# A change to a kernel

A Trainium2 kernel in raw Bass. Each change is traced through the code before it is run; then its result is given, and at the end why.

## The inputs

From the reference program:

~~~python
kernel_name = 'mk_gnn_preln_d4_gnn_r32_57c94d'
~~~

The reference program's inputs, by name, type and shape:

~~~text
x: float32 [3125, 64]
src: int32 [50000]
dst: int32 [50000]
edge_attr_16: float32 [50000, 16]
edge_attr_3: float32 [50000, 3]
edge_weight: float32 [50000]
L0_gnn_We: float32 [16, 64]
L0_gnn_be: float32 [64]
L0_gnn_W1: float32 [64, 64]
L0_gnn_b1: float32 [64]
L0_gnn_W2: float32 [64, 64]
L0_gnn_b2: float32 [64]
L2_gnn_W_node: float32 [3, 64, 64]
L2_gnn_W_e1: float32 [3, 3, 64]
L2_gnn_b_e1: float32 [3, 64]
L2_gnn_W_e2: float32 [3, 64, 64]
L2_gnn_b_e2: float32 [3, 64]
L2_gnn_Wa1: float32 [3, 131, 64]
L2_gnn_ba1: float32 [3, 64]
L2_gnn_Wa2: float32 [3, 64, 1]
L2_gnn_ba2: float32 [3, 1]
L2_gnn_bias: float32 [3, 64]
L2_gnn_ln_g: float32 [3, 64]
L2_gnn_ln_b: float32 [3, 64]
L3_gnn_W: float32 [64, 128]
L3_gnn_bn_gamma: float32 [64]
L3_gnn_bn_beta: float32 [64]
L3_gnn_bn_mean: float32 [64]
L3_gnn_bn_var: float32 [64]
~~~

## The kernel

This version passes the check below. Parts that the changes do not touch are left out, as marked.

~~~python
from contextlib import ExitStack
import concourse.bass as bass
from concourse import mybir
F32 = mybir.dt.float32
BF16 = mybir.dt.bfloat16
F16 = mybir.dt.float16
I16 = mybir.dt.int16
I32 = mybir.dt.int32
ALU = mybir.AluOpType
ACT = mybir.ActivationFunctionType
AX_X = mybir.AxisListType.X
N, E, D = 3125, 50000, 64
LO, HI = 125, 25
EP, EJ = 125, 400
DA, DB = 16, 3
T = 416
K = 4
U = 8
CH = 4
UC = U // CH
CT = K * UC
BODY = K * U
NB = T // BODY
assert NB * BODY == T and T >= E // 128 + HI
R = 4
STEPS, ALPHA = 10, 0.1
LAYERS = 3
LN_EPS = 1e-5
C = 24
C_ATT3, C_ONE, C_W, C_KEY, C_OTHER = DA, DA + DB, DA + DB + 1, DA + DB + 2, DA + DB + 3
C2, C2_KEY, C2_OTHER = 4, 0, 1
# ... lines 32 to 37 stand in the diff
BINS = HI * CG
PER2 = 11
PER_U = (5, 6)
PER_BODY = PER2 * U // 2
STEPS_D = NB * PER_BODY
TABLE_W = 576
assert STEPS_D >= T - 1 + BINS - HI and STEPS_D <= TABLE_W and HI - (CG - 1) * CB == 1
EV = 2
EO = 4
DB0 = 6
NR = 8
GROUPS = (3, 3, 3, 3, 2, 3)
NG = len(GROUPS)
GROUP_AT = [NR + sum(GROUPS[:g]) for g in range(NG)]
assert NR + sum(GROUPS) == HI and GROUPS[-1] * CW <= HI * D
LATE_G = min(g for g in range(NG) if GROUP_AT[g] + GROUPS[g] > (CG - 2) * CB)
TURN_BANK = (6, 7, 5)
assert NR <= (CG - 2) * CB
GR, GC, GP = 4, EJ // 4, 32
CHUNKS = [4] + [8] * 12
CHUNK_AT = [sum(CHUNKS[:c]) for c in range(len(CHUNKS))]
NC_ = len(CHUNKS)
CR = max(CHUNKS)
assert sum(CHUNKS) == GC and GR * CHUNKS[0] == 2 * SG and CR * GR == 2 * 2 * SG
JR = 8
EP_L0, EP_L2, EP_L3 = 0, 1, 1 + LAYERS
AB, AP, MW = 7, 68, 96
assert (AB - 1) * AP + MW <= 512 and 4 * AB >= HI and AP > D
ACC_LAST = (HI - 1) // AB * 512 + (HI - 1) % AB * AP
QB = 4
NQ = -(-HI // QB)
def gnn_kernel(nc, x, src, dst, edge_attr_16, edge_attr_3, edge_weight,
               We, be, W1, b1, W2, b2,
               W_node, W_e1, b_e1, W_e2, b_e2, Wa1, ba1, Wa2, ba2, bias2, ln_g, ln_b,
               W3, bn_gamma, bn_beta, bn_mean, bn_var, out):
    with ExitStack() as ctx:
        def sb(name, shape, dt=F32):
# ... lines 75 to 81 stand in the diff
        table2 = nc.dram_tensor("table2", [N, 2 * D], F32).ap()
        pair_rows = nc.dram_tensor("pair_rows", [GR, GC, EP], F16).ap()
        dst_rows = nc.dram_tensor("dst_rows", [GR, GC, EP], F16).ap()
        steps_of = nc.dram_tensor("steps_of", [3, BINS + 1], F32).ap()
        starts = nc.dram_tensor("starts", [2, HI], F32).ap()
        iota_row = sb("iota_row", [128, 128])
        iota_row_b = sb("iota_row_b", [128, 128], BF16)
        iota_col_h = sb("iota_col_h", [128, CW], F16)
        iota_p = sb("iota_p", [128, 1])
        ident = sb("ident", [128, 128])
        ident_b = sb("ident_b", [128, 128], BF16)
        p32 = sb("p32", [128, 1])
        g_of = sb("g_of", [128, 1])
        ones_b = sb("ones_b", [128, EJ], BF16)
        zeros = sb("zeros", [128, CW])
        zeros_b = sb("zeros_b", [128, 512], BF16)
        acc_at = sb("acc_at", [1, 2, T], I32)
        tab_at = sb("tab_at", [1, 2, T], I32)
# ... lines 100 to 106 stand in the diff
        hs, hs2, fs, t1, t2 = (nodes[0:LO, i, :].rearrange("p (h d) -> p h d", h=HI) for i in range(5))
        spare = nodes[:].rearrange("p i c -> p (i c)")
        src_one = spare[0:EP, 0:EJ * HI // 2].bitcast(BF16).rearrange("p (j s) -> p j s", j=EJ)
        spare_at = EJ * HI // 2
        prod = spare[0:EP, spare_at:spare_at + GR * CR * HI].rearrange("p (j s) -> p j s", s=HI)
        spare_at += GR * CR * HI
        junk = spare[0:EP, spare_at:spare_at + JR * 63].bitcast(F16).rearrange("p (k e) -> p k e", k=JR)[:, :, 0:EP]
        spare_at += JR * 63
        turned_keys = spare[0:GC, spare_at:spare_at + GR * EP].bitcast(F16).rearrange("p (s c) -> p s c", s=2)
        spare_at += GR * EP
        iota_d, iota_g, same_d, earlier_g = (spare[:, spare_at + 128 * i:spare_at + 128 * (i + 1)] for i in range(4))
        assert spare_at + 4 * 128 <= 5 * HI * D
        mean = sb("mean", [LO, HI])
        var = sb("var", [LO, HI])
        rstd = sb("rstd", [LO, HI])
        deg = sb("deg", [LO, 2, HI])
        inv_deg = sb("inv_deg", [LO, 2, HI])
        keep = sb("keep", [LO, HI])
        last_in = sb("last_in", [LO, HI])
        wl0 = sb("wl0", [K * C, K, D])
        w1s = sb("w1s", [128, D])
        w2s = sb("w2s", [128, D])
        b1c = sb("b1c", [128, 1])
        b2r = sb("b2r", [LO, D])
        wz = sb("wz", [K * C, K, D])
        wt = sb("wt", [K * C, K // 2, 2 * D])
        we2 = sb("we2", [128, 2 * D])
        wn = sb("wn", [128, D])
        wnT = sb("wnT", [D, 2, D])
        wa1 = sb("wa1", [D, 2, D])
        wcat = sb("wcat", [128, 3 * D])
        wa2r = sb("wa2r", [128, D])
        ba2c = sb("ba2c", [128, 1])
        be2r = sb("be2r", [LO, D])
        biasr = sb("biasr", [LO, D])
        lngr = sb("lngr", [LO, D])
        lnbr = sb("lnbr", [LO, D])
        floors = sb("floors", [LO, LAYERS])
        floor = sb("floor", [LO, 1])
        w3s = sb("w3s", [D, 2 * D])
        bnc = sb("bnc", [D, 2])
        bnr = sb("bnr", [LO, 4, D])
        w3d = sb("w3d", [D, 2, 2, D])
        w3T = sb("w3T", [128, 2 * D])
        WORDS = 35700
        arena = sb("arena", [128, WORDS])
        used = [0]
        def carve(shape, dt=F32):
            n = 1
            for d in shape[1:]:
                n *= d
            w = -(-n // 2) if dt in (BF16, F16) else n
            assert used[0] + w <= WORDS, (used[0], w)
            a = arena[0:shape[0], used[0]:used[0] + w]
            used[0] += w
            if dt != F32:
                a = a.bitcast(dt)[:, 0:n]
            if len(shape) > 2:
                names = "abcd"[:len(shape) - 1]
                a = a.rearrange(f"p ({' '.join(names)}) -> p {' '.join(names)}",
                                **{x: d for x, d in zip(names, shape[1:])})
            return a
        TABLES = 4 * TABLE_W + BINS + 1
        KEEP_FROM = WORDS - TABLES - HI * (CG * CB)
        used[0] = KEEP_FROM
        assert KEEP_FROM % 4 == 0 and TABLE_W % 4 == 0 and PER_BODY % 4 == 0
        bank_of = carve([1, TABLE_W], I32)
        need = carve([1, TABLE_W], I32)
        tile_of = carve([1, TABLE_W], I32)
        key_of = carve([1, TABLE_W], I32)
        bin_end = carve([1, BINS], I32)
        used[0] = WORDS - HI * (CG * CB)
        deg_parts = carve([128, HI, CG * CB])
        used[0] = 0
        key = carve([EP, 2, EJ])
        lo = carve([EP, 2, EJ])
        hi = carve([EP, 2, EJ])
        ta = carve([EP, 2, EJ])
        pair = carve([EP, EJ])
# ... lines 186 to 192 stand in the diff
        bin_end_f = carve([1, BINS])
        tables_from = used[0]
        begun = carve([128, 2, TABLE_W])
        bin_of = carve([1, TABLE_W])
        turn_of = carve([1, TABLE_W])
        used[0] = tables_from
        earlier = carve([128, HI, GC + 1])
        looked = carve([128, 2, HI, CR])
        dst_in = carve([128, 2, CR * EP], F16)
        tri = carve([EP, EP], F16)
        d_before = carve([HI, 128])
        all_d = carve([HI, 128])
        here = carve([128, HI])
        total = carve([128, HI])
        below = carve([128, HI])
        tiles = carve([128, HI])
        col_sums = carve([128, 2, HI])
        ends = carve([128, 2, HI])
        one_each = carve([128, HI])
        row_end = carve([128, 1])
        row_end_128 = carve([128, 1])
        row_tiles = carve([128, 1])
        start_of = carve([128, HI])
        d_start = carve([128, 1])
        base = carve([128, 2, HI])
        bin_from = carve([HI, CG])
        bin_to = carve([HI, CG])
        bin_steps = carve([HI, CG])
        bin_incl = carve([HI, CG])
        last_tile = carve([HI, 1])
        step_of_bin = carve([HI, 3, CG])
        zero = carve([1, 1])
        wgt = carve([EP, EJ])
        at3 = carve([EP, EJ, DB])
        key_i = carve([EP, 2, EJ], I32)
        pair_in = carve([EP, 2, GR, CR * EP], F16)
        dst_oneT = carve([128, 2, CR * EP])
        fill = carve([128, T // 8, C])
        fill2 = carve([128, T // 4, C2])
        at16 = carve([EP, EJ, DA])
        dst_one = carve([EP, 2, GC, GP], BF16)
        assert used[0] <= KEEP_FROM, (used[0], KEEP_FROM)
        used[0] = 0
        pay = carve([128, CH, CT, C])
        pay2 = carve([128, CH, CT, C2])
        rows = carve([128, U, K, 2 * D])
        oh = carve([128, R, K, 128])
        payT = carve([K * C, R, 128])
        s1 = carve([128, R, 2, K, D])
        msg = carve([128, R, K, MW])
        dense_from = used[0]
        all_rows = carve([128, T, C])
        rows_to = used[0]
# ... lines 246 to 251 left out
        lo_col = carve([128, T])
        src_blk = carve([128, T])
        src_all = carve([128, T])
        w_left = carve([128, 3, T])
        w_parts = carve([128, T, 3], BF16)
        rel_key = carve([128, CG, T])
# ... lines 258 to 284 left out
        def projected_bank(q, side, width):
            return ps[0:LO, q % 3 * 2 + side, 0:QB // 2 * width].rearrange("p (j c) -> p j c", c=width)
        def projected(q, first, last, width):
# ... lines 288 to 290 left out
            return ps[0:LO, q % 3 * 2:q % 3 * 2 + 2, 0:QB // 2 * width].rearrange("p i (j c) -> p j i c", c=width)[:, :, :, first:last]
# ... lines 292 to 320 left out
        def payT0(v_):
            return ps[0:K * C, 4 + v_ % 2, K * D:K * D + 128]
        def payT_ps(bank):
            return ps[0:K * C, bank, 0:128]
# ... lines 325 to 353 left out
        gathered = [sem(f"gathered{u}") for u in range(U)]
# ... lines 355 to 404 left out
        staged = sem("staged")
        scattered = [sem("scattered0"), sem("scattered1")]
# ... lines 407 to 429 left out
        for k in range(K):
            block_loads += [(wl0[C * k:C * k + DA, k, :], We), (wl0[C * k + C_ONE:C * k + C_ONE + 1, k, :], be.unsqueeze(0))]
        def layer_loads(l):
# ... lines 433 to 437 left out
            for k in range(K):
                q, f = k // 2, (k % 2) * D
                r, o = C * k + C_ATT3, C * k + C_ONE
                a += [(wz[r:r + DB, k, :], Wa1[l, 2 * D:2 * D + DB]), (wz[o:o + 1, k, :], ba1[l].unsqueeze(0)),
                      (wt[r:r + DB, q, f:f + D], W_e1[l]), (wt[o:o + 1, q, f:f + D], b_e1[l].unsqueeze(0))]
# ... lines 443 to 447 left out
        def hold(eng, semaphore, value):
            eng.wait_ge(semaphore, value)
            eng.sem_inc(held, 1)
# ... lines 451 to 460 left out
        def fours(eng, tables):
            held_values = {}
            def fetch(i, u):
                lo_, hi_ = first_step(u) // 4, (first_step(u) + PER_U[u % 2] - 1) // 4
                for q in range(lo_, hi_ + 1):
                    if u == 0 or q > (first_step(u) - 1) // 4:
                        for name, (table_, lowest, highest) in tables.items():
                            values = load_values(eng, table_[0:1, bass.ds(i * PER_BODY + 4 * q, 4)], lowest, highest)
# ... lines 469 to 483 left out
        def _(sp):
            sp.dma_start(key_i[:, 1, :], dst.rearrange("(p j) -> p j", p=EP)).then_inc(loaded0, 16)
            sp.dma_start(key_i[:, 0, :], src.rearrange("(p j) -> p j", p=EP)).then_inc(loaded0, 16)
            for to, frm in loads:
                sp.dma_start(to, frm).then_inc(loaded, 16)
            sp.dma_start(wgt, edge_weight.rearrange("(p j) -> p j", p=EP)).then_inc(at_loaded, 16)
# ... lines 490 to 507 left out
            by_part = rows_dst.rearrange("(p t) c -> p t c", p=128)
            for i in range(8):
                n = T // 8
                sp.dma_start(by_part[:, i * n:(i + 1) * n, :], fill).then_inc(filled, 16)
            sp.dma_start(at16, edge_attr_16.rearrange("(p j) c -> p j c", p=EP)).then_inc(at16_loaded, 16)
            sp.dma_start(at3, edge_attr_3.rearrange("(p j) c -> p j c", p=EP)).then_inc(at_loaded, 16)
# ... lines 514 to 520 left out
            for i in range(4):
                n = T // 4
# ... lines 523 to 550 left out
                    sp.dma_start(to[p], frm[p]).then_inc(table_in, 16)
            def stream(ep, frm, to):
                view = frm.rearrange("(p t) c -> p t c", p=128)
                with sp.Fori(0, NB) as i:
                    m = ep * NB + i
                    for c in range(CH):
                        sp.wait_ge(slots_free, m * U + (c + 1) * UC)
                        sp.dma_start(to[:, c, :, :], view[:, bass.ds(i * BODY + c * CT, CT), :]).then_inc(pay_in[c], 16)
            table_sb = table.rearrange("(p h) d -> p h d", p=LO)
            table2_sb = table2.rearrange("(p h) d -> p h d", p=LO)
            write_table(table_sb, hs[:], EP_L0)
            for h in range(2):
                sp.wait_ge(scattered[h], 16 * SG * G2)
            sp.wait_ge(blk_ready, 1)
            quarter = T // 4
            for i in range(4):
                ts = slice(i * quarter, (i + 1) * quarter)
                sp.dma_start(all_rows[:, ts, :], by_part[:, ts, :]).then_inc(all_in, 16)
            stream(EP_L0, rows_dst, pay)
            sp.wait_ge(acc_done, 1)
            for g in range(EO):
                sp.wait_ge(ev_out[g], 16 * (1 + len(range(g, BINS, EO))))
            for c in range(CG - 1):
                sp.dma_start(kept[:, c], dense[c, :, 0:NR, :]).then_inc(kept_in, 16)
            sp.dma_start(kept_last, dense[CG - 1, :, :, 0:LO]).then_inc(kept_in, 16)
            sp.wait_ge(layer1_start, 1)
            with sp.Fori(0, STEPS) as s:
                with sp.Fori(0, CG - 1) as c:
                    for g in range(NG):
                        sp.wait_ge(slot_used, (s * (CG - 1) + c) * NG + (g + 1))
                        if g == NG - 1:
                            sp.wait_ge(last_slot_free, 1)
                        sp.dma_start(slots[g], dense[bass.ds(c, 1), :, GROUP_AT[g]:GROUP_AT[g] + GROUPS[g], :].rearrange(
                            "o p b w -> (o p) b w")).then_inc(slot_in[g], 16)
            for l in range(LAYERS):
                sp.wait_ge(acc_done, l + EP_L2)
                for to, frm in layer_loads(l):
                    sp.dma_start(to, frm).then_inc(layer_w, 16)
                sp.wait_ge(layer_w_free, l + 1)
                for to, frm in norm_loads(l):
                    sp.dma_start(to, frm).then_inc(norm_w, 16)
                write_projected(table2_sb, tab2, l + 1)
                stream(l + EP_L2, rows_dst, pay)
            write_projected(table_sb, t1[:], LAYERS + 1)
            for h in range(2):
                sp.wait_ge(scattered[h], 2 * 16 * SG * G2)
            stream(EP_L3, rows_src, pay2)
            sp.wait_ge(node_ready, EP_L3 + 2)
            sp.dma_start(out.rearrange("(p h) d -> p h d", p=LO), xs[:]).then_inc(out_done, 16)
            sp.wait_ge(out_done, 16)
        @block.gpsimd
        def _(pool):
            nc.gpsimd.iota(iota_row[:], [[1, 128]], base=0, channel_multiplier=0, allow_small_or_imprecise_dtypes=True)
            nc.gpsimd.iota(iota_p[:], [[0, 1]], base=0, channel_multiplier=1, allow_small_or_imprecise_dtypes=True)
# ... lines 605 to 610 stand in the diff
            nc.gpsimd.memset(zero[:], 0.0)
            nc.gpsimd.memset(bin_col[:], 0.0)
            pool.drain()
            pool.sem_inc(consts, 1)
            nc.gpsimd.memset(stage[:, :, :, 0:C_ONE], 0.0)
            nc.gpsimd.memset(stage[:, :, :, C_ONE:C_ONE + 1], 1.0)
            nc.gpsimd.memset(stage[:, :, :, C_ONE + 1:C], 0.0)
            nc.gpsimd.memset(wl0[:], 0.0)
            nc.gpsimd.memset(wz[:], 0.0)
            nc.gpsimd.memset(wt[:], 0.0)
            nc.gpsimd.memset(we2[:], 0.0)
            nc.gpsimd.memset(floors[:, 0:LAYERS - 1], 0.0)
            nc.gpsimd.memset(floors[:, LAYERS - 1:LAYERS], -3.0e38)
            nc.gpsimd.memset(fill[:, :, 0:C_KEY], 0.0)
            nc.gpsimd.memset(fill[:, :, C_KEY:C_KEY + 1], -1.0)
            nc.gpsimd.memset(fill[:, :, C_KEY + 1:C], 0.0)
            nc.gpsimd.memset(fill2[:, :, C2_KEY:C2_KEY + 1], -1.0)
            nc.gpsimd.memset(fill2[:, :, C2_KEY + 1:C2], 0.0)
            pool.drain()
            pool.sem_inc(consts, 1)
            def scatter(n, to, copies, places, width, other=None):
                def prepare(i, h, wait):
                    js = bass.ds((i * 2 + h) * SG, SG)
                    if wait:
# ... lines 635 to 651 stand in the diff
                        send(h, range(SG // 2))
                        if h == 0:
                            prepare(i, 1, not first)
                        elif not last:
                            prepare(i + 1, 0, True)
                        send(h, range(SG // 2, SG))
                prepare(0, 0, n > 0)
                two_groups(0, n == 0, False)
                with pool.Fori(1, G2 - 1) as i:
                    two_groups(i, False, False)
                two_groups(G2 - 1, False, True)
            def scatter_dst():
                for q in range(2 * G2):
                    h, j0 = q % 2, q * SG
# ... lines 666 to 673 stand in the diff
                with pool.Fori(0, NB) as i:
                    m = ep * NB + i
                    for c in range(CH):
                        pool.wait_ge(pay_in[c], 16 * (m + 1))
# ... lines 678 to 683 stand in the diff
                                    bass.IndirectOffsetOnAxis(ap=p[:, c, j, c_other:c_other + 1].bitcast(I32), axis=0)).then_inc(gathered[u], 16)
            pool.wait_ge(filled, 16 * 8)
            scatter_dst()
            gather(EP_L0, pay, C_OTHER, table, D)
            pool.wait_ge(src_filled, 16 * 4)
            pool.wait_ge(made_rows, 1)
            pool.wait_ge(placed, 2 * NC_)
            scatter(1, rows_src, [(C2_KEY, None, lo_src[:]), (C2_OTHER, None, dst_f[:])], pos_src[:], C2, C2_OTHER)
            for l in range(LAYERS):
                gather(l + EP_L2, pay, C_OTHER, table2, 2 * D)
            gather(EP_L3, pay2, C2_OTHER, table, D)
        @block.vector
        def _(v):
            done = [0]
            def link(ins):
                done[0] += 1
                ins.then_inc(dve_step, 1)
                v.wait_ge(dve_step, done[0])
            def steps(loop, count, index):
                start, n = done[0], [0]
                def link_in(ins):
                    n[0] += 1
                    ins.then_inc(dve_step, 1)
                    v.wait_ge(dve_step, index * count + (start + n[0]))
                return link_in
            def over_d(a):
                return a.unsqueeze(2).to_broadcast([LO, HI, D])
            def over_hi(a):
                return a.unsqueeze(1).to_broadcast([LO, HI, D])
            sqrts = [0]
            def layer_norm(link, frm, to, tmp, n):
                link(nc.vector.tensor_reduce(mean[:], frm, AX_X, ALU.add))
                link(nc.vector.tensor_scalar(mean[:], mean[:], 1.0 / D, None, ALU.mult))
                link(nc.vector.tensor_tensor(to, frm, over_d(mean[:]), ALU.subtract))
                link(nc.vector.tensor_tensor(tmp, to, to, ALU.mult))
                link(nc.vector.tensor_reduce(var[:], tmp, AX_X, ALU.add))
                nc.vector.tensor_scalar(var[:], var[:], 1.0 / D, LN_EPS, ALU.mult, ALU.add).then_inc(sqrt_in, 1)
                v.wait_ge(sqrt_out, n + 1)
                link(nc.vector.reciprocal(rstd[:], rstd[:]))
                link(nc.vector.tensor_tensor(to, to, over_d(rstd[:]), ALU.mult))
            LN_LINKS = 7
            v.sem_inc(proj_read, 1)
            v.sem_inc(layer_w_free, 1)
            v.sem_inc(turned_read, 1)
            v.wait_ge(consts, 1)
            nc.vector.memset(ones_b[:], 1.0)
            nc.vector.memset(zeros[:], 0.0)
            nc.vector.memset(zeros_b[:], 0.0)
            nc.vector.tensor_copy(iota_row_b[:], iota_row[:])
            nc.vector.tensor_copy(iota_col_h[:], iota_t[:, 0:CW])
            nc.vector.tensor_scalar(ident_b[:], iota_row[:], iota_p[:, 0:1], None, ALU.is_equal)
            nc.vector.tensor_scalar(tri, iota_row[0:EP, 0:EP], iota_p[0:EP, 0:1], None, ALU.is_lt)
            link(nc.vector.tensor_scalar(ident[:], iota_row[:], iota_p[:, 0:1], None, ALU.is_equal))
            v.sem_inc(dve_consts, 1)
            v.wait_ge(loaded0, 16 * 2)
            link(nc.vector.tensor_copy(key, key_i))
            link(nc.vector.tensor_scalar(ta, key, 1.0 / HI, -0.48, ALU.mult, ALU.add))
            link(nc.vector.tensor_scalar(ta, ta, ROUND, None, ALU.add))
            link(nc.vector.tensor_scalar(lo, ta, -ROUND, None, ALU.add))
            link(nc.vector.scalar_tensor_tensor(hi, lo, -float(HI), key, ALU.mult, ALU.add))
# ... lines 744 to 747 left out
            for q in range(4):
                js = slice(q * GC, (q + 1) * GC)
                if q >= 2:
                    v.wait_ge(counted, (GC * (q - 1) + 20 * GR - 1) // (20 * GR))
                nc.vector.tensor_tensor(dst_one[:, q % 2], hib[:, 1, js].unsqueeze(2).to_broadcast([EP, GC, GP]),
                                        iota_row_b[0:EP, 0:GP].unsqueeze(1).to_broadcast([EP, GC, GP]), ALU.is_equal)
                nc.vector.tensor_tensor(src_one[:, js, :], hib[:, 0, js].unsqueeze(2).to_broadcast([EP, GC, HI]),
# ... lines 755 to 764 left out
            def compare(upto):
                for j in range(done_tiles[0], upto):
                    r, g = divmod(j, GR)
# ... lines 768 to 795 left out
            link(nc.vector.tensor_tensor(base[:, 0, :], ends[:, 1, :], total, ALU.subtract))
# ... lines 797 to 801 left out
            link(nc.vector.tensor_copy(bin_from, base[0:HI, 0, 0::CB]))
            link(nc.vector.scalar_tensor_tensor(base[:, 0, :], base[:, 0, :], row_end_128[:, 0:1], below, ALU.add, ALU.add))
            def look_up(m):
# ... lines 805 to 811 left out
                nc.vector.tensor_tensor(looked[:, m % 2, :, 0:n], earlier[:, :, r0:r0 + n],
                                        base[:, m // NC_, :].unsqueeze(2).to_broadcast([128, HI, n]), ALU.add).then_inc(looked_ready, 1)
            def place(order, to):
                look_up(order * NC_)
                for c in range(NC_):
# ... lines 817 to 823 left out
                    js = slice(GR * r0, GR * (r0 + n))
                    v.wait_ge(looked_up, m + 1)
                    found = ps[0:EP, m % 2 * GR:(m % 2 + 1) * GR, 0:n * HI].rearrange("p g (r s) -> p g r s", r=n)
                    mine = src_one[:, js, :].rearrange("p (r g) s -> p g r s", g=GR)
                    kept_ = prod[:, 0:GR * n, :].rearrange("p (g r) s -> p g r s", g=GR)
                    pos_c, tq = pos[:, js], ta[:, 0, js]
# ... lines 830 to 833 left out
                    link(nc.vector.tensor_tensor(pos_c, pos_c, in_tile[:, js], ALU.add))
# ... lines 835 to 838 left out
                    nc.vector.scalar_tensor_tensor(to[:, js], pos_c, float(T), tq, ALU.mult, ALU.add).then_inc(placed, 1)
            place(0, pos_dst)
# ... lines 841 to 843 left out
            link(nc.vector.scalar_tensor_tensor(base[:, 1, :], start_of, 128.0, col_sums[:, 1, :], ALU.mult, ALU.add))
            link(nc.vector.tensor_tensor(base[:, 1, :], base[:, 1, :], below, ALU.add))
# ... lines 846 to 886 left out
            link(nc.vector.scalar_tensor_tensor(step_of_bin[:, 2, :], iota_row[0:HI, 0:CG], float(T), step_of_bin[:, 1, :], ALU.mult, ALU.add))
# ... lines 888 to 904 left out
            for x, to, most in ((1, tile_of, T - 1), (2, key_of, CG * T - 1)):
                link(nc.vector.tensor_tensor(turn_of.rearrange(two, b=2), step_sums(x), iota_t[0:1, :].rearrange(two, b=2), ALU.add))
                link(nc.vector.tensor_scalar(to, turn_of, float(most), None, ALU.min))
            for x in range(2):
                ins = nc.vector.tensor_scalar(begun[0:HI, x, 0:T], iota_t[0:HI, 0:T], start_col[0:HI, x:x + 1], None, ALU.is_ge)
            ins.then_inc(starts_ready, 1)
            v.wait_ge(starts_summed, 2)
            for side, bank in ((1, 5), (0, 6)):
                block_of, bank_no = bin_of[:, 0:T], turn_of[:, 0:T]
                link(nc.vector.tensor_scalar(block_of, ps[0:1, bank, 0:T], -1.0, None, ALU.add))
# ... lines 915 to 922 left out
            src_bits = all_rows[:, :, C_OTHER].bitcast(I32)
            v.wait_ge(all_in, 16 * 4)
            nc.vector.tensor_copy(w_left[:, 0, :], all_rows[:, :, C_W])
# ... lines 926 to 930 left out
            link(nc.vector.scalar_tensor_tensor(src_blk, src_blk, float(LO), all_rows[:, :, C_KEY], ALU.mult, ALU.add))
            for g in range(CG):
                nc.vector.tensor_scalar(rel_key[:, g, :], src_blk, float(-g * CW), None, ALU.add)
            for part in range(3):
                link(nc.vector.tensor_copy(w_parts[:, :, part], w_left[:, part, :]))
                if part < 2:
                    link(nc.vector.tensor_tensor(w_left[:, part + 1, :], w_left[:, part, :], w_parts[:, :, part], ALU.subtract))
            flat_keys = rel_key.rearrange("p g t -> p (g t)")
            operand_at, fetch_operands = fours(v, {"tile": (tile_of, 0, T - 1), "key": (key_of, 0, CG * T - 1)})
            def dense_operands(i, u):
                first = first_step(u)
                for k in range(PER_U[u % 2]):
# ... lines 943 to 945 left out
                    if (first + k) % 2:
                        nc.vector.scalar_tensor_tensor(
                            lhs[:, slot], iota_row_b[:].unsqueeze(1).to_broadcast([128, 3, 128]), lo_col[:, bass.ds(tile_at, 1)],
                            w_parts[:, bass.ds(tile_at, 1), :].rearrange("p o c -> p (o c)").unsqueeze(2).to_broadcast([128, 3, 128]),
                            ALU.is_equal, ALU.mult)
                    else:
                        for part in range(3):
                            nc.vector.tensor_scalar(lhs[:, slot, part, :], iota_row_b[:], lo_col[:, bass.ds(tile_at, 1)],
                                                    w_left[:, part, bass.ds(tile_at, 1)], ALU.is_equal, ALU.mult)
                    nc.vector.tensor_scalar(rhs[:, slot, :], iota_col_h[:], flat_keys[:, bass.ds(key_at, 1)], None,
                                            ALU.is_equal).then_inc(op_ready, 1)
            def one_hots(m, v_, p, c_key, weights, turned):
# ... lines 958 to 961 left out
                j0 = v_ * K % CT
                if weights:
                    nc.vector.tensor_copy(of(msg, v_)[:, :, D], p[:, c, j0:j0 + K, C_W])
                for k in range(K):
                    key_at = p[:, c, j0 + k, c_key:c_key + 1]
# ... lines 967 to 972 left out
            def add_local_rows(m, v_, n1, edge):
                v.wait_ge(lin_ready, m * U + (v_ + 1))
                v.wait_ge(gathered[v_ % U], 16 * K * (m + 1))
# ... lines 976 to 989 left out
            def turn0(i, u, before, more):
                if u == 0:
                    fetch_operands(i, u)
                if before == 0:
                    one_hots(i, u, pay, C_KEY, True, False)
                    turn_keys(i, u)
                if more:
                    one_hots(i, u + 1, pay, C_KEY, True, False)
# ... lines 998 to 1048 left out
            def next_h(n, bank, first, count, h, h_next):
                bl = bass.ds(first, count)
# ... lines 1051 to 1074 left out
            for l in range(LAYERS):
# ... lines 1076 to 1082 left out
                lk(nc.vector.tensor_copy(floor[:], floors[:, bass.ds(l, 1)]))
                v.sem_inc(hs_ready, 1)
                hold(v, table_in, 32 * (NQ * l + 1))
# ... lines 1086 to 1102 left out
                def turn2(i, u, before, more):
                    m = (l + EP_L2) * NB + i
                    n1 = (l * NB + i) * U + u
                    if before == 0:
                        one_hots(m, u, pay, C_KEY, False, True)
                    if more:
                        one_hots(m, u + 1, pay, C_KEY, False, True)
# ... lines 1110 to 1119 left out
                hold(v, norm_w, 16 * 3 * (l + 1))
# ... lines 1121 to 1126 left out
                layer_norm(lk, t1[:], t2[:], t1[:], l + 4)
                lk(nc.vector.tensor_tensor(t2[:], t2[:], over_hi(lngr[:]), ALU.mult))
                lk(nc.vector.tensor_tensor(t2[:], t2[:], over_hi(lnbr[:]), ALU.add))
                lk(nc.vector.scalar_tensor_tensor(hs[:], t2[:], floor[:, 0:1], hs[:], ALU.max, ALU.add))
                v.sem_inc(layer_w_free, 1)
                assert ln[0] == COUNT, ln[0]
            done[0] += COUNT * LAYERS
            link(nc.vector.tensor_tensor(xs[:], xs[:], hs[:], ALU.add))
            layer_norm(link, xs[:], t1[:], t2[:], 4 + LAYERS)
            link(nc.vector.tensor_scalar(hs[:], t1[:], 0.0, None, ALU.max))
            v.sem_inc(hs_ready, 1)
            for q in range(NQ):
                v.wait_ge(proj_done, groups_before(LAYERS + 1) + (q + 2))
                nc.vector.tensor_tensor(group_of(t2, q), projected(q, 0, D, 2 * D), over_group(bnr[:, 1, :], q), ALU.add)
                nc.vector.tensor_copy(group_of(t1, q), projected(q, D, 2 * D, 2 * D)).then_inc(proj_read, 1)
            v.wait_ge(proj_read, groups_before(LAYERS + 2) + 1)
            v.sem_inc(node_ready, 1)
            link(nc.vector.tensor_copy(local_b[:, :, 0], t2[:]))
            link(nc.vector.tensor_tensor(t2[:], t2[:], local_b[:, :, 0], ALU.subtract))
            link(nc.vector.tensor_copy(local_b[:, :, 1], t2[:]))
            link(nc.vector.tensor_tensor(t2[:], t2[:], local_b[:, :, 1], ALU.subtract))
            link(nc.vector.tensor_copy(local_b[:, :, 2], t2[:]))
            v.sem_inc(local_ready, 1)
            def turn3(i, u, before, more):
                m = i + EP_L3 * NB
                if before == 0:
                    one_hots(m, u, pay2, C2_KEY, False, True)
                if more:
                    one_hots(m, u + 1, pay2, C2_KEY, False, True)
                add_local_rows(m, u, (i + LAYERS * NB) * U + u, False)
            over_units(v, turn3)
            v.wait_ge(acc_done, EP_L3 + 1)
            nc.vector.tensor_tensor(in_full(xs), in_full(xs), acc_full[:, :, :, 0:D], ALU.add)
            nc.vector.tensor_tensor(in_rest(xs), in_rest(xs), acc_rest[:, :, 0:D], ALU.add).then_inc(node_ready, 1)
        @block.scalar
        def _(a):
            def root(to, frm, n):
                a.wait_ge(sqrt_in, n + 1)
                nc.scalar.activation(to, frm, ACT.Sqrt).then_inc(sqrt_out, 1)
            a.sem_inc(slot_used, NG)
            for g in range(EO):
                a.sem_inc(ev_out[g], 16)
            a.wait_ge(dve_consts, 1)
            for s in range(2):
                a.wait_ge(keys_turned, s + 1)
                nc.scalar.copy(turned_keys[:, s, :], ps[0:GC, 5 + s, 0:GR * EP]).then_inc(keys_copied, 1)
            for b in range(GC // 20):
                a.wait_ge(counted, b + 1)
                nc.scalar.copy(earlier[:, :, 1 + 20 * b:21 + 20 * b],
                               ps[:, b, 0:20 * HI].rearrange("p (r s) -> p s r", s=HI)).then_inc(counts_out, 1)
            a.wait_ge(lo_ready, 1)
            nc.scalar.copy(lo_src[:], lo[:, 0, :])
            nc.scalar.copy(dst_f[:], key[:, 1, :]).then_inc(made_rows, 1)
            def stage_rows(q):
# ... lines 1181 to 1200 stand in the diff
                blocks = CB if g < CG - 1 else 1
                slot, bank = q % EO, DB0 + q % EV
                b = d * CG + g
                a.wait_ge(ev_out[slot], c * (16 * CB * CG // EO) + 16 * (q // EO + 1))
                hold(a, built, end)
                for r in range(blocks):
                    ins = nc.scalar.activation(ev[:, slot, r * LO:(r + 1) * LO], ps[:, bank, r * LO:(r + 1) * LO], ACT.Copy,
                                               accum_out=deg_parts[:, bass.ds(d, 1), g * CB + r])
                ins.then_inc(ev_ready, 1)
                a.wait_ge(ev_ready, b + 1)
                nc.scalar.copy(ps[:, bank, 0:blocks * LO], zeros[:, 0:blocks * LO]).then_inc(bank_free, 1)
                to = dense[bass.ds(c, 1), :, g * CB:g * CB + blocks, at_col:at_col + LO].rearrange("o p b w -> (o p) b w")
                a.dma_start(to, ev[:, slot, 0:blocks * LO].rearrange("p (b w) -> p b w", b=blocks)).then_inc(ev_out[slot], 16)
            def ends_of(d):
                return load_counts(a, bin_end[0:1, bass.ds(d * CG, CG)], PER2 + 1, PER2 + STEPS_D)
            with a.Fori(0, CG - 1) as c:
                for dd in range(CB):
                    d = c * CB + dd
                    ends = ends_of(d)
                    for g in range(CG):
                        evict(d, c, dd * LO, dd * CG + g, g, ends[g])
            ends = ends_of(HI - 1)
            for g in range(CG):
                evict(HI - 1, CG - 1, 0, g, g, ends[g])
            def payload(m, v_, bank):
                a.wait_ge(slots_free, m * U + (v_ + U - R + 1))
                a.wait_ge(tr_ready, m * U + (v_ + 1))
                nc.scalar.copy(of(payT, v_), payT_ps(bank)).then_inc(payT_ready, 1)
            def take_turned(ph):
                for q in range(NQ):
                    n = count_of(q)
                    rows_ = slice(0, min(n, 2) * D)
                    pairs_ = slice(0, (n + 1) // 2)
                    a.wait_ge(stT_done, groups_before(ph) + (q + 1))
                    a.wait_ge(proj_done, groups_before(ph) + q)
                    nc.scalar.copy(hTs[rows_, q % 2, pairs_, 0:LO], turned_pairs(q)[rows_, pairs_, 0:LO]).then_inc(hT_ready, 1)
            for q in range(NQ):
                n = count_of(q)
                a.wait_ge(mlp_done, q + 1)
                a.wait_ge(proj_done, q)
                for side in range(min(n, 2)):
                    half = slice(side * D, (side + 1) * D)
                    ins = nc.scalar.activation(uTs[half, q % 2, 0:(n + 1) // 2, 0:LO], hidden_half(side, (n + 1) // 2), ACT.Gelu,
                                               bias=b1c[half, 0:1])
                ins.then_inc(uT_ready, 1)
            root(inv_deg[:], inv_deg[:], 1)
            root(rstd[:], var[:], 2)
            def take(n, to, frm):
                a.wait_ge(turned, n + 1)
                nc.scalar.copy(to, frm).then_inc(oT_ready, 1)
            with a.Fori(0, STEPS) as s:
                with a.Fori(0, (CG - 1) // 2) as i:
                    for p in range(2):
# ... lines 1254 to 1258 left out
            for l in range(LAYERS):
                a.wait_ge(w_mm, 2 * l + 1)
                nc.scalar.copy(wnT[:], ps[0:D, 7, 0:2 * D].rearrange("p (i d) -> p i d", i=2)).then_inc(w_prep, 1)
                a.wait_ge(w_mm, 2 * l + 2)
                nc.scalar.copy(wcat[:, 0:D], wn[:])
                nc.scalar.copy(wcat[:, D:3 * D], ps[:, 7, 128:128 + 2 * D]).then_inc(w_prep, 1)
                a.wait_ge(hs_ready, l + 2)
                take_turned(l + 1)
                def turn2(i, u, before, more):
                    m = (l + EP_L2) * NB + i
                    def prepare(v_):
# ... lines 1270 to 1274 left out
                        nc.scalar.copy(of(ohT, v_), ohT_ps).then_inc(ohT_ready, 1)
# ... lines 1276 to 1287 left out
            def turn3(i, u, before, more):
                m = i + EP_L3 * NB
                def prepare(v_):
                    a.wait_ge(slots_free, m * U + (v_ + U - R + 1))
                    a.wait_ge(ohT_done, (i + LAYERS * NB) * U + (v_ + 1))
                    nc.scalar.copy(of(ohT, v_), ohT_ps).then_inc(ohT_ready, 1)
# ... lines 1294 to 1301 left out
        def _(pe):
# ... lines 1303 to 1313 left out
            for j in range(EJ):
                r, g = divmod(j, GR)
# ... lines 1316 to 1351 left out
            for x in range(2):
                ins = mm(ps[0:1, 5 + x, 0:T], one_each[0:HI, 0:1], begun[0:HI, x, 0:T])
# ... lines 1354 to 1362 left out
            def dense_steps(i, u):
# ... lines 1364 to 1366 left out
                for k in range(PER_U[u % 2]):
                    slot = (first + k) % PER2
                    pe.reg_alu(at_least_one, step_at["need", first + k], 1, ALU.max)
                    hold(pe, bank_free, at_least_one)
                    pe.wait_ge(op_ready, i * PER_BODY + (first + k + 1))
                    for part in range(3):
                        ins = mm(flat[:, bass.ds(step_at["bank", first + k], CW)], lhs[:, slot, part, :], rhs[:, slot, :], start=False, stop=False)
# ... lines 1374 to 1384 left out
            def load_unit(table_, side, i, v_, highest):
                return load4(table_[0:1, side, bass.ds(i * BODY + v_ * K, K)], 0, highest)
# ... lines 1387 to 1392 left out
            def sum_up(i, m, v_, side):
# ... lines 1394 to 1396 left out
                for k in range(K):
                    ins = mm(flat[:, bass.ds(offs[k], MW)], of(oh, v_)[:, k, :], of(msg, v_)[:, k, :], start=False, stop=False)
                ins.then_inc(slots_free, 1)
            clear(0).then_inc(slots_free, U)
            def turn0(i, u, before, more):
# ... lines 1402 to 1409 left out
                pe.wait_ge(gathered[u], 16 * K * (i + 1))
# ... lines 1411 to 1453 left out
            def times(bank, h, b, bin_, width, half, first, last):
                return mm(ps[half * D:(half + 1) * D, bank, 0:width], h[:, b, :], bin_, start=first, stop=last)
# ... lines 1456 to 1488 left out
            def project(ph, w, width):
                turn_pairs(0)
                turn_pairs(1)
                for q in range(NQ):
                    hold(pe, hT_ready, groups_before(ph) + (q + 1))
                    if q + 2 < NQ:
                        turn_pairs(q + 2)
                    hold(pe, proj_read, groups_before(ph) + (q - 1))
                    for k in range(count_of(q)):
                        half = slice(k % 2 * D, (k % 2 + 1) * D)
                        ins = mm(projected_bank(q, k % 2, width)[:, k // 2, :], hTs[half, q % 2, k // 2, 0:LO], w[half, 0:width])
# ... lines 1500 to 1505 left out
            def add_local(v_, offs):
                table_rows = local_b.rearrange("p h s d -> p (h s d)")
                for k in range(K):
                    ins = mm(ps[:, 4 + k // 2, k % 2 * LT:(k % 2 + 1) * LT], ohT[0:LO, v_ % R, k, :],
                             table_rows[:, bass.ds(offs[k], LT)], start=k % 2 == 0)
                return ins
            for l in range(LAYERS):
                hold(pe, layer_w, 16 * LW * (l + 1))
                nc.tensor.transpose(ps[0:D, 7, 0:2 * D], wn[:], ident[:]).then_inc(w_mm, 1)
                hold(pe, w_prep, 2 * l + 1)
                mm(ps[:, 7, 128:128 + 2 * D], wnT[:].rearrange("p i d -> p (i d)"), wa1[:].rearrange("p s d -> p (s d)")).then_inc(w_mm, 1)
                hold(pe, w_prep, 2 * l + 2)
                hold(pe, hs_ready, l + 2)
                project(l + 1, wcat, 3 * D)
                hold(pe, proj_read, groups_before(l + 2) + 1)
                clear(l + EP_L2)
                hold(pe, local_ready, l + 1)
# ... lines 1523 to 1580 left out
def kernel(**inputs):
# ... lines 1582 to 1587 left out
    for name in _INS:
        a = _np.ascontiguousarray(inputs[name])
        arrays[f"in_{name}_dram"] = a
        args.append(nc.dram_tensor(f"in_{name}_dram", a.shape, _mybir.dt.from_np(a.dtype), kind="ExternalInput").ap())
    for i, (shape, dtype) in enumerate(_OUTS):
        dt = _mybir.dt.from_np(_np.dtype(dtype))
        args.append(nc.dram_tensor(f"out_{i}_dram", shape, dt, kind="ExternalOutput").ap())
# ... lines 1595 to 1598 left out
~~~

## The check

Each version is built for the chip and then run in the instruction-level simulator with its race detector on. The run must end, and the outputs must be finite and agree with the reference within bounds. A version can fail by a data race, a semaphore race, a deadlock, NaN or inf, wrong values, a read of memory that it has not written, or a refusal by the build. The simulator fills memory that was never written with NaN and refuses most reads of bytes that still belong to an earlier tile. The race detector takes semaphore waits and drains, with what follows from them, as order. Queue order serves between TensorE's matmuls and transposes, except in the row-tile case below; on another engine it does not order a compute instruction's write after an earlier compute instruction's read, whatever the distance. It also counts as data races, when nothing orders them, two engines on one PSUM bank and 32-partition quadrant, reads included; two matmuls from different row tiles of one tiling mode into one bank and quadrant; and two Pool instructions in which different Q7 cores both read or both write the same 16 partitions, the cores being counted from each operand's start partition. A wait on an engine's compute instruction covers its earlier compute instructions. Most reads of SBUF or PSUM bytes last written under another tensor's name are refused, padding included.

## Change 1, to the kernel above

~~~diff
--- before.py
+++ after.py
@@ -32,6 +32,7 @@
 SG = 8
 G2 = EJ // SG // 2
 ROUND = 12582912.0
+ROOT_AT = 40
 CB = 4
 CG = -(-HI // CB)
 CW = CB * LO
@@ -75,7 +76,8 @@
             return ctx.enter_context(nc.sbuf_tensor(name, shape, dt))
         def sem(name):
             return ctx.enter_context(nc.semaphore(name))
-        rows_dst = nc.dram_tensor("rows_dst", [128 * T, C], F32).ap()
+        rows_all = nc.dram_tensor("rows_dst", [128 * T + (128 - EP) * EJ, C], F32).ap()
+        rows_dst = rows_all[0:128 * T]
         rows_src = nc.dram_tensor("rows_src", [128 * T, C2], F32).ap()
         dense = nc.dram_tensor("dense", [CG, 128, HI, CW], F32).ap()
         table = nc.dram_tensor("table", [N, D], F32).ap()
@@ -100,7 +102,7 @@
         lo_src = sb("lo_src", [EP, EJ])
         dst_f = sb("dst_f", [EP, EJ])
         pos_src = sb("pos_src", [EP, EJ], I32)
-        stage = sb("stage", [EP, 2, SG, C])
+        stage = sb("stage", [128, 2, SG, C])
         stage_at = sb("stage_at", [EP, 2, SG], I32)
         xs = sb("xs", [LO, HI, D])
         nodes = sb("nodes", [128, 5, HI * D])
@@ -186,7 +188,8 @@
         hib = carve([EP, 2, EJ], BF16)
         in_tile = ta[:, 1, :]
         pos = hi[:, 0, :]
-        pos_dst = carve([EP, EJ], I32)
+        pos_all = carve([128, EJ], I32)
+        pos_dst = pos_all[0:EP]
         iota_t = carve([128, TABLE_W])
         bin_col = carve([128, 10])
         start_col = carve([128, 2])
@@ -605,6 +608,7 @@
             nc.gpsimd.iota(iota_t, [[1, TABLE_W]], base=0, channel_multiplier=0, allow_small_or_imprecise_dtypes=True)
             nc.gpsimd.iota(iota_d, [[0, GR], [1, GP]], base=0, channel_multiplier=0, allow_small_or_imprecise_dtypes=True)
             nc.gpsimd.iota(iota_g, [[1, GR], [0, GP]], base=0, channel_multiplier=0, allow_small_or_imprecise_dtypes=True)
+            nc.gpsimd.iota(pos_all, [[1, EJ]], base=128 * T - EP * EJ, channel_multiplier=EJ)
             nc.gpsimd.memset(earlier[:, :, 0:1], 0.0)
             nc.gpsimd.memset(one_each[:], 1.0)
             nc.gpsimd.memset(all_d[:], 1.0)
@@ -635,17 +639,17 @@
                         hold(pool, scattered[h], (i + n * G2) * (16 * SG))
                     for lo_c, hi_c, part in copies:
                         if hi_c is None and lo_c == other:
-                            nc.gpsimd.tensor_copy(stage[:, h, :, lo_c].bitcast(I32), part[:, js])
+                            nc.gpsimd.tensor_copy(stage[0:EP, h, :, lo_c].bitcast(I32), part[:, js])
                         elif hi_c is None:
-                            nc.gpsimd.tensor_copy(stage[:, h, :, lo_c], part[:, js])
+                            nc.gpsimd.tensor_copy(stage[0:EP, h, :, lo_c], part[:, js])
                         else:
-                            nc.gpsimd.tensor_copy(stage[:, h, :, lo_c:hi_c], part[:, js, 0:hi_c - lo_c])
+                            nc.gpsimd.tensor_copy(stage[0:EP, h, :, lo_c:hi_c], part[:, js, 0:hi_c - lo_c])
                     nc.gpsimd.tensor_copy(stage_at[:, h, :], places[:, js]).then_inc(staged, 1)
                 def send(h, columns):
                     for j in columns:
                         nc.gpsimd.indirect_dma_start(
                             to, bass.IndirectOffsetOnAxis(ap=stage_at[:, h, j:j + 1], axis=0),
-                            stage[:, h, j, 0:width], None).then_inc(scattered[h], 16)
+                            stage[0:EP, h, j, 0:width], None).then_inc(scattered[h], 16)
                 def two_groups(i, first, last):
                     for h in range(2):
                         hold(pool, staged, (i + n * G2) * 2 + (h + 1))
@@ -666,8 +670,10 @@
                     pool.wait_ge(staged, q + 1)
                     pool.wait_ge(placed, next(c for c in range(NC_) if j0 + SG <= GR * (CHUNK_AT[c] + CHUNKS[c])) + 1)
                     for j in range(SG):
+                        if j == 2 and q:
+                            hold(pool, scattered[1 - h], 16 * SG * ((q - 1) // 2 + 1))
                         nc.gpsimd.indirect_dma_start(
-                            rows_dst, bass.IndirectOffsetOnAxis(ap=pos_dst[:, j0 + j:j0 + j + 1], axis=0),
+                            rows_all, bass.IndirectOffsetOnAxis(ap=pos_all[:, j0 + j:j0 + j + 1], axis=0),
                             stage[:, h, j, :], None).then_inc(scattered[h], 16)
             def gather(ep, p, c_other, frm, width):
                 hold(pool, table_in, 32 * (NQ * ep + 1))
@@ -678,6 +684,8 @@
                         hold(pool, slots_free, m * U + (c + 1) * UC)
                         for u in range(c * U // CH, (c + 1) * U // CH):
                             for k in range(K):
+                                if u and k == 2:
+                                    hold(pool, gathered[u - 1], 16 * K * (m + 1))
                                 j = (u * K + k) % CT
                                 nc.gpsimd.indirect_dma_start(
                                     rows[:, u, k, 0:width], None, frm,
@@ -1181,20 +1189,20 @@
                 h, js = q % 2, slice(q * SG, (q + 1) * SG)
                 if q >= 2:
                     a.wait_ge(scattered[h], q // 2 * (16 * SG))
-                nc.scalar.copy(stage[:, h, :, 0:DA], at16[:, js, :])
-                nc.scalar.copy(stage[:, h, :, C_ATT3:C_ATT3 + DB], at3[:, js, :])
-                nc.scalar.copy(stage[:, h, :, C_W], wgt[:, js])
-                nc.scalar.copy(stage[:, h, :, C_KEY], lo[:, 1, js])
-                nc.scalar.copy(stage[:, h, :, C_OTHER].bitcast(I32), key_i[:, 0, js]).then_inc(staged, 1)
+                nc.scalar.copy(stage[0:EP, h, :, 0:DA], at16[:, js, :])
+                nc.scalar.copy(stage[0:EP, h, :, C_ATT3:C_ATT3 + DB], at3[:, js, :])
+                nc.scalar.copy(stage[0:EP, h, :, C_W], wgt[:, js])
+                nc.scalar.copy(stage[0:EP, h, :, C_KEY], lo[:, 1, js])
+                nc.scalar.copy(stage[0:EP, h, :, C_OTHER].bitcast(I32), key_i[:, 0, js]).then_inc(staged, 1)
             a.wait_ge(at_loaded, 16 * 2)
             a.wait_ge(at16_loaded, 16)
-            for q in range(G2):
+            for q in range(ROOT_AT):
                 stage_rows(q)
             root(rstd[:], var[:], 0)
             a.wait_ge(bn_var_ready, 1)
             nc.scalar.activation(bnc[:, 1:2], bnc[:, 1:2], ACT.Sqrt)
             nc.scalar.activation(bnr[:, 3, :], bnr[:, 3, :], ACT.Sqrt).then_inc(bn_root_ready, 1)
-            for q in range(G2, 2 * G2):
+            for q in range(ROOT_AT, 2 * G2):
                 stage_rows(q)
             a.wait_ge(blk_ready, 1)
             def evict(d, c, at_col, q, g, end):
~~~

### Trace

1. Hunks in diff order.
- `ROOT_AT = 40` is a new constant.
- DRAM tensor "rows_dst" grows from 128·T to 128·T + 3·400 rows. `rows_all` names all of it and `rows_dst` its first 128·T rows.
- `stage` goes from 125 to 128 partitions.
- `pos_all` is carved as [128, 400] I32, and `pos_dst` is its first 125 partitions.
- Pool gains an iota into `pos_all`.
- In `scatter`, the copies and the send take `stage[0:EP]`.
- In `scatter_dst`, there is a hold at j == 2 for q ≥ 1 on `scattered[1 - h]`. Target and offsets become `rows_all` and `pos_all`.
- In `gather`, there is a hold at k == 2 for u ≥ 1 on `gathered[u - 1]`.
- ScalarE's staging copies take `stage[0:EP]`, and the root moves from after 25 groups to after 40.

2. Space. `stage` has 2·8·24 words per partition before and after. `pos_all` takes 400 words like the old `pos_dst`, so no later carve offset moves. SBUF use does not grow; DRAM grows by 1200·24·4 = 115200 bytes.

3. Junk indices. T = 416, so 128·T = 53248 and EP·EJ = 50000, which gives base 3248. Partition p, column j holds 3248 + 400p + j. Partition 125, column 0 gives 53248, the first row past `rows_dst`. Partition 127, column 399 gives 3248 + 50800 + 399 = 54447. The tensor has 53248 + 1200 = 54448 rows, so the last index is in bounds. Indices of partitions 125–127 are distinct across p and j, so no two scatters write one junk row.

4. Do partitions 0–124 ever scatter with iota values, or does the iota land over placed ones? The iota precedes `pool.drain()` and the first `pool.sem_inc(consts, 1)`, and the Vector side begins with `v.wait_ge(consts, 1)`. So `place(0, pos_dst)` writes after it. The scatter waits `placed` for the chunk that covers columns j0..j0+7. For q = 0 that is chunk 0 (16 columns), value 1; for q = 25, columns up to 208 fall to chunk 6 (16 + 192), value 7; for q = 49, columns up to 400 need value 13. Each index read for p < 125 is a placed one.

5. The index read of partitions 125–127 sees iota bytes, ordered by Pool's own drain before any DMA is issued. The Trainium skill warns that consecutive Pool instructions do not order the Q7 cores; the drain stands between them here. All bytes belong to the tensor "arena" under both views. Could a later overlay (`pay`, `rows`, `all_rows`) reach those words early? SP waits `scattered[h]` at 16·8·25 = 3200 for both halves before `all_in` and before `stream`, and Pool's gathers wait on `pay_in[c]`, which `stream` raises after those waits. The overlays' words were already read by scatters on 125 partitions, and no printed writer touches only the last three.

6. `stage` partitions 125–127: three memsets cover columns 0:C_ONE, C_ONE and C_ONE+1:C over the whole tensor, now 128 partitions, followed by a drain and a second `consts` increment. The scatter reads `stage[:, h, j, :]`, 24 columns, all written. ScalarE and the later Pool copies touch only `0:EP`, matching their 125-partition sources. The offsets [128, 1] match a [128, 24] source; the second scatter has `stage_at` of 125 against `stage[0:EP, ...]`. Shapes agree in both.

7. Could ScalarE overwrite `stage` under a scatter still reading it? `a.wait_ge(scattered[h], q // 2 * (16 * SG))`: for q = 2 it asks 128 on half 0, which is group 0 complete; for q = 49 it asks 24·128, groups 1..47 of half 1. The wider DMA still increments 16, so those counts stand.

8. New hold in `scatter_dst`. For q = 1, h = 1: `scattered[0]` ≥ 128·(0//2 + 1) = 128, group 0, all eight issued earlier. For q = 2: `scattered[1]` ≥ 128, group 1. For q = 25: `scattered[0]` ≥ 128·13, groups 0,2,...,24, thirteen of them. For q = 49: `scattered[0]` ≥ 128·25. In each case the value equals everything yet issued on that semaphore, so no later DMA can help to meet it and no unissued one is needed.

9. New hold in `gather`. Trip m issues 4 gathers per unit, 64 on `gathered[u]`. At u = 1, k = 2, m = 0: `gathered[0]` ≥ 64, all four issued. At u = 7, m = 12: `gathered[6]` ≥ 64·13. For the last call, ep = 4, m = 52 + i, and each of the four prior calls left 13·64, so the total is 64·(m+1). The consumers wait the same amount: `v.wait_ge(gathered[v_ % U], 16 * K * (m + 1))`. The gathers need no further consumer step once issued, so Pool cannot stall here. The `held` increments only grow a counter; no printed line waits on it.

10. Deadlock over `ROOT_AT`: does the Vector engine need `sqrt_out` 1 before ScalarE can stage group 39? Group 39 waits `scattered[1]` ≥ 19·128, so groups up to 37 are scattered. Columns to 304 = 16 + 32·9 need `placed` ≥ 10. The old order needed group 24 staged before the root, thus group 22, columns to 184, chunk 6, `placed` ≥ 7. A cycle would need a Vector wait on the root before chunk 9 is placed.

11. The call of `layer_norm` with n = 0 is not printed. It feeds `hs`, which SP writes through `write_table(table_sb, hs[:], EP_L0)`. `hs` is `nodes[0:LO, 0]`, words 0–1599, and `src_one` lies at words 0–4999 of the same tensor. `place` reads `src_one` for `mine`, so `hs` cannot be formed until the placements that use it end. On the printed lines the root request belongs after `place(0, ...)`, with every `placed` through 13 already given. Then groups 0–39 complete with no root, ScalarE reaches `a.wait_ge(sqrt_in, 1)`, and the last ten groups follow. The consumer lines of `bn_root_ready` are left out.

12. Ordering lost by the move: groups 25–39 no longer imply the root done. Full `scattered` counts still imply it, as groups 40–49 come after it, and later ScalarE work keeps its place. No printed wait uses a count between those.

13. DRAM. `rows_dst` is a contiguous prefix, so `"(p t) c -> p t c"` with p = 128 still gives 416 rows each. Fills touch only the prefix and `pool.wait_ge(filled, 16 * 8)` precedes the scatters. Junk rows are written once and never read. The iota writes SBUF with an integer dtype, and its largest value, 54447, is far below 2^24.

14. Weighing. No fault was found on the printed lines. The riskiest new access is the scatter through `pos_all` partitions 125–127, closed by the iota ahead of `pool.drain()` and the row count 128·T + 1200. The remaining doubt is an unprinted Vector wait on a root inside `place(0, ...)`, which the aliasing of `hs` and `src_one` speaks against. The forecast is a pass.

Verdict before the run: it passes the check (chance of passing: 86 in 100).

### Result

The version passed the check. It also gave the right result on a Trainium2 chip.

## Why change 1 passed

A near version failed with a semaphore race:

~~~text
SemaphoreRace: Pool (I-845) waits for semaphore $191 scattered0 >= 32, which can be met by Pool (I-834) (incremented it to 16), Pool (I-837) (incremented it to 32) and also by Pool (I-840) (incremented it to 48), Pool (I-843) (incremented it to 64): on hardware the wait may pass after either.
~~~

From that version to this one:

~~~diff
--- before.py
+++ after.py
@@ -671,8 +671,6 @@
                     pool.wait_ge(placed, next(c for c in range(NC_) if j0 + SG <= GR * (CHUNK_AT[c] + CHUNKS[c])) + 1)
                     for j in range(SG):
-                        n = q * SG + j
-                        if j % 2 == 0 and n >= 4:
-                            q4, j4 = divmod(n - 3, SG)
-                            hold(pool, scattered[q4 % 2], 16 * (q4 // 2 * SG + (j4 + 1)))
+                        if j == 2 and q:
+                            hold(pool, scattered[1 - h], 16 * SG * ((q - 1) // 2 + 1))
                         nc.gpsimd.indirect_dma_start(
                             rows_all, bass.IndirectOffsetOnAxis(ap=pos_all[:, j0 + j:j0 + j + 1], axis=0),
@@ -687,6 +685,6 @@
                         for u in range(c * U // CH, (c + 1) * U // CH):
                             for k in range(K):
-                                if u and k % 2 == 0:
-                                    hold(pool, gathered[u - 1], 16 * (K * m + (k + 2)))
+                                if u and k == 2:
+                                    hold(pool, gathered[u - 1], 16 * K * (m + 1))
                                 j = (u * K + k) % CT
                                 nc.gpsimd.indirect_dma_start(
~~~

The easiest thing to break was the new throttle in `scatter_dst`: several scatters share one semaphore per half, so a wait must ask for everything issued on it, except what is ordered after the increments it counts.

The near version did not. At q = 0, j = 4 its n is 4, and `divmod(n - 3, SG)` gives (0, 1), so the hold asked `scattered[0]` >= 32 with four scatters issued, worth 64. The message matches: I-834 and I-837 make 32, yet I-840 and I-843 can also meet the wait.

The Trainium skill's DMA page gives the same rule: with two DMAs in flight on one semaphore, a later one's engine completions can fill the count before an earlier one has landed.

This version holds `scattered[1 - h]` at `16 * SG * ((q - 1) // 2 + 1)`. At q = 1 that is 128, all eight scatters of group 0; at q = 49 it is 3200, all 25 even groups. Group q itself increments the other semaphore, and the next increments on the held one are issued after the hold.

The gather hold is repaired alike: `16 * (K * m + (k + 2))` asked 32 of 64 at m = 0, u = 1, k = 0 (that race was not run), while `16 * K * (m + 1)` asks for all four gathers of unit u - 1.

The trace in hindsight. The forecast was right. Steps 8 and 9 decided it: each hold asks for every increment yet issued on its semaphore (128 at q = 1, 25·128 at q = 49, 64·(m+1) for a gather unit).

Step 12 is false in "No printed wait uses a count between those": the new hold at q = 30 asks `scattered[1]` for 128·15, ending at group 29. It is harmless, since that wait only paces Pool's scatters.

Step 11 rested on left-out lines: the first `layer_norm` call is not printed, and its place after `place(0, ...)` was inferred from the aliasing of `hs` and `src_one`. The passing run settles that the moved root makes no deadlock there.

To carry over. When a throttle wait is added on a semaphore that several queued DMAs increment, compare its value with all increments issued by then: a smaller value can be met by a later DMA that is not ordered after the counted increments, while the full sum on a semaphore that gets no new increments before the wait cannot.
